# A change to a kernel

A Trainium2 kernel in raw Bass. Each change is traced through the code before it is run; then its result is given, and at the end why.

## The inputs

From the reference program:

~~~python
kernel_name = 'mk_flamingo_gated_d2_seqx_r2_f53e9f'
~~~

The reference program's inputs, by name, type and shape:

~~~text
x: float32 [8, 512, 512]
ctx_1024: float32 [8, 120, 512]
mask_BxS2_ik0: int32 [8, 120]
g_xattn: float32 [2]
g_ffn: float32 [2]
L0_xattn_W_q: float32 [512, 512]
L0_xattn_W_k: float32 [512, 512]
L0_xattn_W_v: float32 [512, 512]
L0_xattn_W_o: float32 [512, 512]
L0_ffn_Wc: float32 [512, 32, 4]
L0_ffn_bc: float32 [32, 4]
L0_ffn_W1: float32 [32, 4, 512, 32]
L0_ffn_b1: float32 [32, 4, 32]
L0_ffn_W2: float32 [32, 4, 512, 32]
L0_ffn_b2: float32 [32, 4, 512]
L1_xattn_Wq: float32 [512, 512]
L1_xattn_bq: float32 [512]
L1_xattn_Wk: float32 [512, 512]
L1_xattn_bk: float32 [512]
L1_xattn_Wv: float32 [512, 512]
L1_xattn_bv: float32 [512]
L1_xattn_Wo: float32 [512, 512]
L1_xattn_bo: float32 [512]
L1_ffn_W_r: float32 [512, 512]
L1_ffn_W_k: float32 [512, 512]
L1_ffn_W_v: float32 [512, 512]
L1_ffn_mu_r: float32 [512]
L1_ffn_mu_k: float32 [512]
~~~

## The kernel

This version passes the check below. Parts that the changes do not touch are left out, as marked.

~~~python
from collections import namedtuple
from contextlib import ExitStack
import concourse.bass as bass
import numpy as np
from concourse import mybir
ALU = mybir.AluOpType
ACT = mybir.ActivationFunctionType
AX = mybir.AxisListType
F32 = mybir.dt.float32
F32R = mybir.dt.float32r
I32 = mybir.dt.int32
P = 128
B, T, D = 8, 512, 512
S2 = 120
H, DK = 16, 32
C = D // P
NT = T // P
HJ = P // DK
# ... lines 19 to 68 left out
class Place:
    def __init__(self, nc, start, end):
        self.nc, self.here, self.end, self.at = nc, start, end, {}
    def __call__(self, name, shape, dt=F32):
        at = -(-self.here // 32) * 32
        self.here = at + 4 * int(np.prod(shape[1:]))
        assert self.here <= self.end, (name, self.here - self.end)
        self.at[name] = at
        return self.nc.alloc_sbuf_tensor_at(name, shape, dt, offset=at)
    def over(self, name, shape, other, dt=F32):
        return self.nc.alloc_sbuf_tensor_at(name, shape, dt, offset=self.at[other])
# ... lines 80 to 102 left out
def three_passes(pe, out, lhs, rhs, ready=None, begun=False):
    for c in range(C):
        if ready is not None:
            ready(c)
        (ah, al), (bh, bl) = lhs(c), rhs(c)
# ... lines 108 to 111 left out
def keys_and_values(nc, sb, sem, bank, ctx_t, weights, biases, mask, mask_t, x, kh_d, kl_d, v_d, norms_d, following):
    N = B * S2
# ... lines 114 to 117 left out
    wh, wl = [a for a, _ in w_hl], [a for _, a in w_hl]
# ... lines 119 to 123 left out
    vo = sb("kv_vo", [S2, NV, D + 1])
    bk, bv, bv_hl, low_row = sb("kv_bk", [P, C]), sb("kv_bv", [2, D]), sb("kv_bv_hl", [P, D], F32R), sb("kv_low_row", [2, 1])
    one, ones = sb("kv_one", [P, S2]), sb("kv_ones", [P, S2], F32R)
    warm = sb("kv_warm", [P, D], F32R)
    mcol_i, vm = sb("kv_mcol_i", [S2, B], I32), sb("kv_vm", [S2, B])
# ... lines 129 to 132 left out
    full = [sem(f"kv_full{i}") for i in range(NB)]
# ... lines 134 to 152 left out
    def sync(sp):
# ... lines 154 to 166 left out
        def store_v(lay, u):
            n = 8 * lay + u
            sp.wait_ge(v_done, n + 1)
            sp.dma_start(v_d[lay][u * S2:(u + 1) * S2, :], vo[:, n % NV, :]).then_inc(v_st[n % NV], 16)
# ... lines 171 to 241 left out
    def scalar(act):
# ... lines 243 to 253 left out
        for n, (lay, kind, u) in enumerate(units):
# ... lines 255 to 259 left out
            if kind == "v" and lay:
# ... lines 261 to 264 left out
                act.activation(vo[:, k, 0:D], own_bank(n)[0:S2, :], ACT.Copy, scale=vm[:, u:u + 1]).then_inc(v_done, 1)
            else:
                act.wait_ge(full[n % NB], n // NB + 1)
                if kind == "v":
# ... lines 269 to 271 left out
                    act.activation(vo[:, k, 0:D], own_bank(n)[0:S2, :], ACT.Copy).then_inc(v_done, 1)
# ... lines 273 to 285 left out
    def vector(dve):
# ... lines 287 to 291 left out
        def mask_tables():
# ... lines 293 to 295 left out
            steps.link(dve.tensor_reduce(share[:, :], held[:, :].rearrange("p (b s) -> p b s", s=S2), AX.X, ALU.add))
# ... lines 297 to 301 left out
            steps.link(dve.tensor_tensor(vm[:, :], vm[:, :], empty[0:S2, :], ALU.max))
# ... lines 303 to 327 left out
        for n, (lay, kind, u) in enumerate(units):
# ... lines 329 to 356 left out
            if n in MEANS:
                for c in MEANS[n]:
                    ins = dve.tensor_reduce(mean[:, c], craw[:, c].rearrange("p (b s) -> p b s", s=S2), AX.X, ALU.add)
# ... lines 360 to 363 left out
            if n in FILLS:
                c = FILLS[n]
                by_batch = lambda a: a.rearrange("p (b s) -> p b s", s=S2)
                if c:
                    dve.wait_ge(filled, c)
                steps.link(dve.tensor_tensor(by_batch(fill[:, :]), by_batch(dropped[:, :]),
                                             mean[:, c].unsqueeze(2).broadcast_to([P, B, S2]), ALU.mult))
# ... lines 371 to 384 left out
    def tensor(pe):
        pe.wait_ge(warmed, 1)
        for _ in range(WARM):
            pe.matmul(bank[7][:, :], warm[:, 0:P], warm[:, :], start=True, stop=True)
        for n, (lay, kind, u) in enumerate(units):
# ... lines 390 to 410 left out
            else:
                cols = slice(u * S2, (u + 1) * S2)
                if lay:
                    pe.wait_ge(bv_done, 1)
                    pe.matmul(own_bank(n)[0:S2, :], ones[:, :], bv_hl[:, :], start=True, stop=False)
                last = three_passes(pe, own_bank(n)[0:S2, :],
# ... lines 417 to 422 left out
    def banks_read(pe, left):
        pe.wait_ge(k_lo, 16 - left)
    return Engines(sync, gpsimd, scalar, vector, tensor), banks_read
class Tiles:
    def __init__(self, nc, before, rooms):
        self.nc, self.rooms, self.places = nc, rooms, {}
        self.before = {name: at for place in before for name, at in place.at.items()}
    @property
    def at(self):
        return {name: at for place in self.places.values() for name, at in place.at.items()}
# ... lines 433 to 439 left out
    def over(self, name, shape, other, dt=F32):
        return self.nc.alloc_sbuf_tensor_at(name, shape, dt, offset=self.at[other])
class Uses:
    def __init__(self, before, turn, last, after=(), first=None):
        self.before, self.turn, self.last, self.after = before, turn, last, after
        self.first = turn if first is None else first
    def n(self, i, kind, k):
        known = i is None or isinstance(i, int)
        names = {None: self.before, 0: self.first, B - 1: self.last, B: self.after}.get(i, self.turn) \
            if known else self.turn
        at = [x for x, name in enumerate(names) if name == kind][k]
        if i is None:
            return at
        at += len(self.before)
        if known and i == 0:
            return at
        if known and i == B:
            return at + len(self.first) + len(self.turn) * (B - 2) + len(self.last)
        return i * len(self.turn) + (at + len(self.first) - len(self.turn))
# ... lines 459 to 477 stand in the diff
    TW = (("t", TB), ("w", W))
    MT = (("m", M), ("t", TB))
    FOUR = (*TW, ("v", V), ("m", M))
    n_ = lambda s: f"a{lay}_{s}"
    shapes = dict(
        wqh=([P, C, D], F32R), wql=([P, C, D], F32R), woh=([P, C, D], F32R), wol=([P, C, D], F32R),
        kl=([P, C, S2], F32R), mpick=([P, C, S2], F32R), kbd=([P, C, HJ * S2], F32R), vals=([S2, D + 1], F32),
        pick=([S2, H, DK], F32), bc=([P, C, P], F32R), mx=([P, NT, HJ, DK], F32), ident=([P, P], F32),
        mhalf=([P, NT], F32), gate=([P, 2], F32), part=([P, 1], F32), stats=([P, NT, 6], F32), mv=([P, NT, 2], F32),
        mark=([P, NT + 1], F32), ve=([P, NT], F32), rstd=([P, NT], F32), qh=([P, C, T], F32R), ql=([P, C, T], F32R),
        xth=([P, C, T], F32R), xtl=([P, C, T], F32R), pr=([S2, RING, T], F32), ath=([P, C, T], F32R),
        atl=([P, C, T], F32R), pvs=([P, C, T], F32), mt=([P, T], F32R), rs=([P, TQ], F32), rx=([P, TQ], F32R),
        xn=([P, NT, D], F32), x=([P, XS, NT, D] if route else [P, XS, X_SPAN // 4], F32), xr=([P, C, T], F32), mr=([P, 2 * T], F32), wch=([P, C, ES], F32R),
        wcl=([P, C, ES], F32R), bcol=([P, 1], F32), tie=([P, G], F32), lg=([P, T], F32), gmax=([P, GB], F32),
        perm=([P, T], F32), chosen=([P, NT, ES], F32), bq=([P, C], F32), bo=([P, D], F32), b2h=([ES, D], F32R), b2s=([ES, D], F32),
        b2l=([ES, D], F32R), rp=([ES, NT, GT, D], F32), permb=([ES, T], F32R), sums=([S2, H, DK], F32),
# ... lines 494 to 500 left out
    if route:
        allot(early, "wqh wql kl mpick kbd vals pick bc mx xr wch wcl bcol tie nstats nmv nmark nve nn mt " + small)
        allot(late, "qh ql xth xtl woh wol ath pvs atl rs rx lg gmax perm chosen pr xn x")
        allot(turned_place, "mr")
    else:
        allot(early, "wqh wql xth xtl rp xn permb b2h b2l bo x qh ql pvs woh wol pr ath atl kbd kl mpick vals pick bc b2s mx "
                     "mt rs rx sums bq " + small)
    wqh, wql, woh, wol, kl, mpick, kbd, v, pick, bc, mx, ident, mhalf, gate, part, stats, mv, mark, ve, rstd, qh, ql, \
        xth, xtl, pr, ath, atl, pvs, mt, rs, rx, xn, xs = (tile[n] for n in (
            "wqh wql woh wol kl mpick kbd vals pick bc mx ident mhalf gate part stats mv mark ve rstd qh ql xth xtl pr ath "
# ... lines 511 to 524 left out
    blank = xr[:, 0, :] if route else late.over(n_("blank"), [P, C * P], n_("bc"))[:, :]
    picks = blank[:, 0:C * S2].rearrange("p (c s) -> p c s", c=C)
    xn_0 = None if route else late.over(n_("xn_0"), [P, NT, D], n_("ql"))
    names = ("s0", "s1", "s2", "s3", "v", "w", "t", "m")
    bank = dict(zip(names, eight))
    full, free = {k: sem(n_("full_" + k)) for k in names}, {k: sem(n_("free_" + k)) for k in names}
# ... lines 531 to 540 left out
    normed, step = sem(n_("normed")), sem(n_("step"))
# ... lines 542 to 552 left out
    last_turn = lambda i: isinstance(i, int) and i == B - 1
    first_turn = lambda i: isinstance(i, int) and i == 0
    next_to_last = lambda i: isinstance(i, int) and i == B - 2
    prior = lambda i: None if first_turn(i) else i - 1
# ... lines 557 to 567 left out
    def load_x(sp, j, sem_=x_in):
# ... lines 569 to 572 left out
    def load_keys(sp, j):
        cols = bass.ds(j * S2, S2)
        src = io["kh"].rearrange("(c j p) s -> j p c s", p=DK, j=HJ)
        for a in range(HJ):
            sp.dma_start(f(kbd[a * DK:(a + 1) * DK, :, a * S2:(a + 1) * S2]), src[a][:, :, cols])\
              .then_inc(kbd_in, 16)
        sp.dma_start(f(kl[:, :, :]), rows(io["kl"])[:, :, cols]).then_inc(k_in, 16)
    def load_v(sp, j):
        sp.dma_start(v[:, :], io["v"][bass.ds(j * S2, S2), :]).then_inc(v_in, 16)
# ... lines 582 to 595 left out
    def load_weights(sp):
# ... lines 597 to 599 left out
        sp.dma_start(bcol[:, :], io["bc"].rearrange("(p a) -> p a", a=1)).then_inc(c_in, 16)
# ... lines 601 to 611 left out
    def spread_rows(pool, steps, q):
        rows_of = blank.rearrange("p (g j i) -> p g j i", g=C, j=HJ)
        for d in range(2):
            steps.link(pool.affine_select(out=rows_of, in_=rows_of, compare_op=ALU.not_equal, fill=1.0,
                                          base=-DK * q - d, pattern=[[-2 * HJ, C], [-2, HJ], [0, DK]],
# ... lines 617 to 623 left out
    def constants(pool, n):
# ... lines 625 to 639 left out
        if n == 8:
            steps.link(pool.tensor_copy(bc[:, :, :], blank.rearrange("p (g n) -> p g n", g=C)))
            steps.link(pool.memset(picks, 0.0))
            for j in range(HJ):
                steps.link(pool.affine_select(out=picks, in_=picks, compare_op=ALU.not_equal, fill=1.0,
                                              base=-DK * j, pattern=[[-1, C], [0, S2]], channel_multiplier=1))
# ... lines 646 to 650 left out
    def spread_tables(pool):
        steps = Steps(pool, fchain, CONST_STEPS[0][1] - 1)
        steps.link(pool.memset(picks, 0.0))
        for j in range(HJ):
            steps.link(pool.affine_select(out=picks, in_=picks, compare_op=ALU.not_equal, fill=1.0, base=-DK * j,
                                          pattern=[[-1, C], [0, S2]], channel_multiplier=1))
# ... lines 657 to 660 left out
        steps.link(pool.tensor_copy(bc[:, :, :], blank.rearrange("p (g n) -> p g n", g=C)))
# ... lines 662 to 684 left out
            eng.tensor_tensor(lo[:, c], raw[:, c], f(hi[:, c]), ALU.subtract).then_inc(w_lo[i], 1)
    def first_norm(pool, j, cs):
        by_token = mr[:, :].rearrange("q (p a t) -> q a t p", a=2, t=NT)
        mean, rstd_ = by_token[:, 0], by_token[:, 1]
        of = lambda c: xr[:, c].rearrange("q (t p) -> q t p", p=P)
        for c in cs:
            pool.wait_ge(xr_in, 32 * (j + 1))
            pool.tensor_tensor(of(c), of(c), mean, ALU.subtract).then_inc(centred, 1)
        for c in cs:
            pool.wait_ge(centred, C * j + c + 1)
            pool.tensor_tensor(of(c), of(c), rstd_, ALU.mult).then_inc(scaled, 1)
    def first_norm_high(act, j, cs=range(C)):
        for c in cs:
            act.wait_ge(scaled, C * j + c + 1)
            act.activation(xth[:, c], xr[:, c], ACT.Copy).then_inc(xt_hi, 1)
    def first_norm_low(dve, j, cs=range(C)):
# ... lines 701 to 714 stand in the diff
            sp.wait_ge(front.cleared, 1)
            load_x(sp, 0)
        if u == 7:
            load_perm(sp, 0)
            sp.dma_start(b2[:, :], io["b2"]).then_inc(w_in[2], 16)
            load_gates(sp)
            sp.dma_start(bq[:, :], io["bq"]).then_inc(c_in, 16)
        if u == HALF_U:
            front.half_written(sp)
            for t in range(NT):
                load_experts(sp, 0, t)
            load_query_weight(sp)
        if u == HALF_U + 2:
            sp.wait_ge(const, 2)
            load_keys(sp, 0)
            sp.dma_start(bo[:, :], io["bo"].partition_broadcast(P)).then_inc(bo_in, 16)
# ... lines 731 to 741 left out
    def sync(sp):
# ... lines 743 to 757 left out
            sp.wait_ge(free["t"], TB.n(i, "chosen", 0) + 1)
            sp.dma_start(io["chosen"][:, bass.ds((i - 1) * NT, NT)], chosen[:, :, :]).then_inc(chosen_st, 16)
        def turn(i):
            last, tail = last_turn(i), route and not first_turn(i)
            ahead = not last and not (isinstance(i, int) and i == B - 2)
            if route and last:
                for k, uses in WV:
                    sp.wait_ge(full[k], uses.n(B - 2, "q", 1) + 1)
                sp.wait_ge(xn_st, 16 * (B - 2))
                sp.wait_ge(chosen_st, 16 * (B - 2))
                sp.wait_ge(x_st, 16 * (B - 3))
                after[0].load_ahead(sp, 0)
            if merge and next_to_last(i):
                sp.wait_ge(full["t"], TB.n(i, "merge", 0) + 1)
                after[0].load_x(sp, 0)
            if merge and last:
                sp.wait_ge(x_st, 16 * (B - 2))
# ... lines 775 to 781 stand in the diff
                store_normed(i)
            if route and ahead:
                sp.wait_ge(xt_lo, C * (i + 2))
                if tail:
                    sp.sem_inc(step, 1)
                    sp.wait_ge(norm_st, 16 * i)
                    sp.sem_inc(step, 1)
                load_turned(sp, i + 2)
            if merge and ahead:
                for k, uses in TW:
                    sp.wait_ge(full[k], uses.n(i, "merge", 1) + 1)
                load_perm(sp, i + 2)
                for t in range(NT):
# ... lines 795 to 801 stand in the diff
                    sp.wait_ge(x_st, 16 * i)
                    sp.sem_inc(step, 1)
                    sp.wait_ge(x_in, 16 * i)
                    sp.sem_inc(step, 1)
                load_x(sp, i + XS - 1)
            if merge and ahead:
                if not first_turn(i):
                    sp.wait_ge(x_st, 16 * i)
                    sp.sem_inc(step, 1)
                sp.wait_ge(x_in, 16 * (i + 2))
                sp.sem_inc(step, 1)
                load_x(sp, i + 2)
            if not last:
                sp.wait_ge(full["v"], V.n(i, "pv", 3) + 1)
                load_v(sp, i + 1)
            if merge and next_to_last(i):
                for k, uses in WV:
# ... lines 819 to 821 left out
            if route and ahead_by(i, 3):
                sp.wait_ge(nrstd_done, i + 1)
                sp.sem_inc(step, 1)
                sp.dma_start(io["norms"][i + 3], nn[:, :, :]).then_inc(norm_st, 16)
            if tail:
                store_perm(i)
                if last:
                    sp.wait_ge(xn_st, 16 * (B - 1))
                    after[0].load_ahead(sp, 1)
                else:
                    store_chosen(i)
            for k, uses in WV:
                sp.wait_ge(free[k], uses.n(i, "o", 1) + 1)
                sp.sem_inc(step, 1)
            sp.dma_start(tokens(io["x_out"][i]), xs[:, place_of(i)]).then_inc(x_st, 16)
        sp.wait_ge(const, 4)
        turns(sp, turn, XS - 1 if route else 2, 2)
        if route:
# ... lines 840 to 846 stand in the diff
        sp.wait_ge(x_st, 16 * B)
    def gpsimd(pool):
        if merge:
            constants(pool, 0)
        else:
            low_parts(pool, 1)
        def power(count):
            pool.wait_ge(ve_done, count + 1)
            pool.tensor_tensor(rstd[:, :], ve[:, :], mhalf[:, :], ALU.pow).then_inc(rstd_done, 1)
        def add_bias(j):
            pool.wait_ge(normed, NT * (j + 1))
            for t in range(NT):
                pool.tensor_tensor(xs[:, place_of(j), t], xs[:, place_of(j), t], bo[:, :], ALU.add)\
                    .then_inc(bo_added, 1)
        def add_experts_bias(j, ts):
            if isinstance(j, int) and j == 2 and 0 in ts:
                pool.wait_ge(b2_in, 16)
# ... lines 864 to 867 left out
        def weigh_sums(i):
            pool.wait_ge(v_in, 16 * (i + 1))
            pool.tensor_tensor(sums[:, :, :].rearrange("s h r -> s (h r)"), pick[:, :, :].rearrange("s h r -> s (h r)"),
                               v[:, D:D + 1].broadcast_to([S2, H * DK]), ALU.mult).then_inc(sums_done, 1)
# ... lines 872 to 878 left out
        def turn(i):
            last = last_turn(i)
            if route and not first_turn(i):
# ... lines 882 to 897 left out
            if merge and first_turn(i):
# ... lines 899 to 917 left out
    def scalar(act, step_of=None):
        def turned_high(i, cs):
            for c in cs:
                k, use = turned(i, c)
                act.wait_ge(full[k], use + 1)
                act.activation(xth[:, c], bank[k][:, :], ACT.Copy).then_inc(xt_hi, 1)
        def second_norm(i, cs):
            for c in cs:
                k, uses = TW[c % 2]
                act.wait_ge(full[k], uses.n(i, "ln2", c // 2) + 1)
# ... lines 928 to 944 left out
        def begin(act, n):
            if n == 45:
                act.wait_ge(c_in, 16 * 4)
                act.activation(gate[:, :], gate[:, :], ACT.Tanh).then_inc(gated, 1)
            if n in QUERIES_AFTER:
                queries(None, QUERIES_AFTER[n])
            if n == EARLY_NORM:
                first_norm_high(act, 1)
            if n == BEGUN:
                negated_max(None)
            if n == SCORED:
                for h in range(HJ):
                    k = f"s{h}"
                    act.wait_ge(full[k], S.n(None, "score", -1) + 1)
                    act.activation(pr[:, h % RING, :], bank[k][0:S2, :], ACT.Exp, scale=SCALE).then_inc(free[k], 1)
        if route and step_of is not None:
            return begin(act, step_of)
# ... lines 962 to 969 stand in the diff
                   .then_inc(free[k], 1)
            def values(g):
                act.wait_ge(full["v"], V.n(i, "pv", g) + 1)
                act.activation(pvs[:, g], bank["v"][:, :], ACT.Copy).then_inc(free["v"], 1)
            for h in range(HJ if route and first_turn(i) else 0, 8):
                exp(h)
            values(0)
            if merge and last:
                after[0].transposed(act, None, (0, 1))
            for h in range(8, 12):
                exp(h)
            values(1)
            if tail:
                second_norm(i, (0, 1))
            if merge and last:
                after[0].transposed(act, None, (2, 3))
# ... lines 986 to 990 left out
            if tail:
                second_norm(i, (2, 3))
            if first_turn(i):
                output_weights_high(act)
            if merge and not last:
                turned_high(i, range(C))
            if merge and last:
                after[0].mixes_high(act, 0, 0, (2, 3))
            values(3)
            if merge and last:
                after[0].high_parts(act, 0)
            if not last:
                queries(i, (0,))
            if merge and first_turn(i):
                for of in (2, 3):
                    front.written(act, of)
# ... lines 1007 to 1013 stand in the diff
            if not last:
                queries(i, (2,))
            if route and last:
                after[0].evict_act(act, 0, 1, range(4))
            if tail:
                choices_out(i)
            if not last:
                queries(i, (3,))
                if route and ahead_by(i, 2):
                    first_norm_high(act, i + 2)
                negated_max(i)
            if merge and last:
                after[0].tanh_gate(act)
                after[0].high_parts(act, 1)
                after[0].mixes_high(act, 0, 1)
        def behind(act, p):
# ... lines 1030 to 1057 left out
    def vector(dve, step_of=None):
# ... lines 1059 to 1071 left out
        def later_statistics(i):
            steps = Steps(dve, nchain, NCHAIN * i)
            if first_turn(i):
# ... lines 1075 to 1081 left out
        def later_variance(i):
# ... lines 1083 to 1087 left out
            if not first_turn(i):
# ... lines 1089 to 1110 left out
        def turned_low(i, j, cs):
            for c in cs:
                k, _ = turned(i, c)
# ... lines 1114 to 1132 left out
        def maxima(i, r, ts=range(NT)):
            for t in ts:
                k, use = max_bank(i, r, t)
                dve.wait_ge(full[k], use + 1)
                dve.tensor_reduce(mx[:, t, :, r], bank[k][:, 0:HJ * S2].rearrange("p (a s) -> p a s", a=HJ),
# ... lines 1138 to 1200 left out
        def turn(i):
            last, tail = last_turn(i), route and not first_turn(i)
            steps = Steps(dve, dchain, BEFORE if first_turn(i) else BEFORE + FIRST + TURN * (i - 1))
# ... lines 1204 to 1215 left out
            elif not last:
# ... lines 1217 to 1219 left out
                if first_turn(i):
# ... lines 1221 to 1226 left out
            else:
                dve.wait_ge(x_st, 16 * (B - 2))
                after[0].mixes_first(dve, 0)
            dve.wait_ge(full["m"], M.n(i, "sum", 0) + 1)
            steps.link(dve.reciprocal(rs[:, :], bank["m"][:, 0:TQ]))
            steps.link(dve.tensor_copy(rx[:, :], rs[:, :]))
            dve.scalar_tensor_tensor(out=rx[:, :], in0=f(rx[:, :]), scalar=part[:, 0:1], in1=rs[:, :],
                                     op0=ALU.mult, op1=ALU.add).then_inc(free["m"], 1)
            if route and ahead_by(i, 3):
                later_variance(i)
            if merge and next_to_last(i):
                after[0].variance_first(dve)
            if tail and not last:
                choose(steps, i)
            if not last:
                queries(j, (0,))
# ... lines 1243 to 1249 stand in the diff
                choose(steps, i)
            if not last:
                queries(j, (1, 2))
                maxima(i, 0)
                maxima(i, 1, (0, 1))
                queries(j, (3,))
                maxima(i, 1, (2, 3))
                maxima(i, 2)
            for t in range(NT):
                k, uses = WV[t % 2]
                if merge and next_to_last(i) and t == NT - 1:
                    dve.wait_ge(bo_added, NT * B)
                    after[0].norm_first(dve)
                dve.wait_ge(full[k], uses.n(i, "o", t // 2) + 1)
                if t == 0:
                    if merge:
                        dve.wait_ge(x_in, 16 * (i + 1))
                        dve.wait_ge(bo_added, NT * (i + 1))
                if route and first_turn(i) and t == 0:
# ... lines 1269 to 1293 left out
    def tensor(pe, banks_read=None, step_of=None):
        def first_norm(i, cs):
            pe.wait_ge(normed, NT * (1 if i is None else i + 2))
            for c in cs:
                k, use = turned(i, c)
                pe.wait_ge(free[k], use)
# ... lines 1300 to 1304 left out
        def second_norm(i, cs):
            pe.wait_ge(normed, NT * i)
            for c in cs:
                k, uses = TW[c % 2]
                pe.wait_ge(free[k], uses.n(i, "ln2", c // 2))
# ... lines 1310 to 1313 left out
        def first_ready(i):
            def ready(c):
                if route:
                    pe.wait_ge(xt_lo, C * (0 if i is None else i + 1) + c + 1)
                else:
                    k, use = turned(i, c)
                    pe.wait_ge(free[k], use + 1)
            return ready
        def second_ready(i):
            return lambda c: pe.wait_ge(free[TW[c % 2][0]], TW[c % 2][1].n(i, "ln2", c // 2) + 1)
# ... lines 1324 to 1327 left out
            three_passes(pe, bank[k][:, :], lambda c: (wqh[:, c, cols], wql[:, c, cols]),
                         lambda c: (xth[:, c, :], xtl[:, c, :]),
                         first_ready(i) if m == 0 else None).then_inc(full[k], 1)
        def max_tile(i, j, r, t):
            k, use = max_bank(i, r, t)
            pe.wait_ge(free[k], use)
            if t == 0:
                pe.wait_ge(q_hi, C * j + r + 1)
            pe.matmul(bank[k][:, 0:HJ * S2], qh[:, r, t * P:(t + 1) * P], kbd[:, r, :], start=True, stop=True)\
              .then_inc(full[k], 1)
        def max_rows(i):
            for t in range(NT):
                k, use = max_bank(i, C - 1, t)
                pe.wait_ge(free[k], use + 1)
            pe.wait_ge(free["t"], TB.n(i, "mt", 0))
            for t in range(NT):
                last = pe.transpose(bank["t"][:, t * P:(t + 1) * P], mx[:, t].rearrange("p a m -> p (a m)"),
# ... lines 1345 to 1366 stand in the diff
                pe.wait_ge(permb_in, 16 * (j + 1))
            pe.wait_ge(free[k], uses.n(i, "merge", t // 2))
            out, cols = bank[k], slice(t * P, (t + 1) * P)
            biased = i is not None and not first_turn(i)
            if biased:
                pe.wait_ge(rp_biased, GT * (NT * (i - 1) + t + 1))
            else:
                pe.matmul(out[:, :], permb[:, cols], b2h[:, :], start=True, stop=False, skip_group_check=True)
                pe.matmul(out[:, :], permb[:, cols], b2l[:, :], start=False, stop=False, skip_group_check=True)
                pe.wait_ge(rp_in[t], 16 * GT * (j + 1))
            for a in range(GT):
                col = t * P + a * G
                last = pe.matmul(out[a * G:(a + 1) * G, :], f(permb[:, col:col + G]), rp[:, t, a, :],
                                 start=biased, stop=True, skip_group_check=True)
            last.then_inc(full[k], 1)
        def behind(pe, p):
            if p == 20:
# ... lines 1384 to 1391 left out
            if p in MAXIMA_AT:
                r, ts = MAXIMA_AT[p]
                if p == min(MAXIMA_AT):
                    pe.wait_ge(kbd_in, 16 * HJ)
# ... lines 1396 to 1408 left out
        def begin(pe, n):
            if n == min(QUERIES_AFTER):
                pe.wait_ge(w_lo[0], C)
            if n in MAXIMA_AFTER:
                if n == min(MAXIMA_AFTER):
                    pe.wait_ge(kbd_in, 16 * HJ)
# ... lines 1415 to 1426 left out
        if step_of is not None:
            return begin(pe, step_of) if route else behind(pe, step_of)
        if route:
            banks_read(pe, 1)
        def logits(i):
            pe.wait_ge(free["t"], TB.n(i, "logits", 0))
            three_passes(pe, bank["t"][:, :], lambda c: (wch[:, c, :], wcl[:, c, :]),
                         lambda c: (ath[:, c, :], atl[:, c, :]), second_ready(i)).then_inc(full["t"], 1)
        def choices(i):
            pe.wait_ge(permed, i)
            pe.wait_ge(free["t"], TB.n(i, "chosen", 0))
            for t in range(NT):
                last = pe.transpose(bank["t"][:, t * ES:(t + 1) * ES], perm[:, t * P:(t + 1) * P], ident[:, :])
            last.then_inc(full["t"], 1)
        def turn(i):
            last_, tail = last_turn(i), route and not first_turn(i)
# ... lines 1443 to 1449 stand in the diff
                    if merge:
                        pe.wait_ge(sums_done, i + 1)
                for h in range(HJ * g, HJ * (g + 1)):
                    for q in range(C):
                        ins = pe.matmul(bank["m"][q * DK:(q + 1) * DK, 0:TQ], sums[:, h, :],
                                        pr[:, h % RING, q * TQ:(q + 1) * TQ], start=(h == 0), stop=(h == H - 1),
                                        skip_group_check=True)
                if g == C - 1:
                    ins.then_inc(full["m"], 1)
                pe.wait_ge(free["v"], V.n(i, "pv", g))
                for a in range(HJ):
                    h = HJ * g + a
                    ins = pe.matmul(bank["v"][a * DK:(a + 1) * DK, :], v[:, h * DK:(h + 1) * DK],
                                    pr[:, h % RING, :], start=True, stop=True)
# ... lines 1464 to 1470 stand in the diff
                        at = slice(q * DK, (q + 1) * DK)
                        ins = pe.matmul(bank[f"s{q}"][:, g * TQ:(g + 1) * TQ], bc[at, g, :], rx[at, :], start=True,
                                        stop=True)
                        if g == C - 1:
                            ins.then_inc(full[f"s{q}"], 1)
            if merging:
                merge_tile(i, i + 1, 0)
                merge_tile(i, i + 1, 1)
            scores(i, i, 1)
            if merging:
                merge_tile(i, i + 1, 2)
            values(0)
            if merging:
                merge_tile(i, i + 1, 3)
            if merge and last_:
                pe.wait_ge(free["t"], TB.n(B - 2, "mt", 0) + 1)
                pe.wait_ge(free["w"], W.n(B - 2, "o", 1) + 1)
                after[0].transposes(pe, None, (0, 1))
            scores(i, i, 2)
            values(1)
            if merge and last_:
                after[0].transposes(pe, None, (2, 3))
            if tail:
                second_norm(i, (0, 1))
            scores(i, i, 3)
            values(2)
            if tail:
                second_norm(i, (2, 3))
            if merging:
                first_norm(i, range(C))
            values(3)
            if route and last_:
                after[0].gather(pe, 0, 0)
            if tail:
                pe.wait_ge(e_lo, 1)
                logits(i)
            if route and first_turn(i):
                banks_read(pe, 0)
            if not last_:
                queries(i, 0)
            if route and last_:
                after[0].emptied(pe, 0, 0)
            spread()
# ... lines 1514 to 1520 stand in the diff
                queries(i, 2)
            if tail and not last_:
                choices(i)
            if not last_:
                pe.wait_ge(kbd_in, 16 * HJ * (i + 2))
                for t in range(NT):
                    max_tile(i, i + 1, 0, t)
                queries(i, 3)
                for t in range(NT):
                    max_tile(i, i + 1, 1, t)
            if first_turn(i):
                pe.wait_ge(w_lo[1], C)
            if merge and last_:
                after[0].banks_back(pe)
            for t in range(NT):
                k, uses = WV[t % 2]
                if route and last_ and t == 1:
                    choices(i)
                    after[0].emptied(pe, 0, 1)
                pe.wait_ge(free[k], uses.n(i, "o", t // 2))
                out, cols = bank[k][:, :], slice(t * P, (t + 1) * P)
                pe.wait_ge(a_lo, C * i + t + 1)
                for m in range(C):
                    pe.matmul(out, ath[:, m, cols], woh[:, m, :], start=(m == 0), stop=False)
                    pe.matmul(out, ath[:, m, cols], wol[:, m, :], start=False, stop=False)
                    ins = pe.matmul(out, atl[:, m, cols], woh[:, m, :], start=False, stop=(m == C - 1))
                    if m == C - 1:
                        ins.then_inc(full[k], 1)
                    if not last_:
                        if t < 2:
                            max_tile(i, i + 1, 2 + t, m)
                        if t == NT - 2 and m == 1:
                            max_rows(i)
                        if t == NT - 2 and m == 3:
                            scores(i, i + 1, 0)
# ... lines 1556 to 1562 stand in the diff
            after[0].gather(pe, 0, 4)
            second_norm(B, range(C))
            after[0].gather(pe, 0, 5)
            logits(B)
            after[0].gather(pe, 0, 6)
            choices(B)
            pe.wait_ge(free["t"], TB.n(B, "chosen", 0) + 1)
            after[0].gather(pe, 0, 7, xn)
    def banks_free(pe):
        for k, uses in WV:
            pe.wait_ge(free[k], uses.n(B - 1, "o", 1) + 1)
    if merge:
        return Engines(sync, gpsimd, scalar, vector, tensor), banks_free, ident, mhalf, \
            Behind(load_behind, lambda act, k: scalar(act, k), lambda dve, k: vector(dve, k),
                   lambda pe, k: tensor(pe, None, k))
    ahead = Ahead(load_weights, load_first, load_first_keys, load_second, load_output_weight, constants, first_norm, query_weights_high, query_weights_low,
                  first_norm_high, first_norm_low,
                  lambda act, n: scalar(act, n), lambda dve, n: vector(dve, n), lambda pe, n: tensor(pe, None, n))
    return Engines(sync, gpsimd, scalar, vector, tensor), ahead
def experts(nc, sb, sem, eight, io, behind):
    XQ = NTILE // 4
    WG, WE = EK // 4, 4 * EJ
    SETS, TS = NTILE // 4, 4
# ... lines 1586 to 1614 left out
    def use(n, a):
# ... lines 1616 to 1658 left out
    def sync(sp):
        for c in range(C):
            for s in range(SETS):
                for a in range(4):
                    b, n = use(SETS * c + s, a)
# ... lines 1664 to 1688 left out
    def gathered(c, s, a):
        b, _ = use(SETS * c + s, a)
# ... lines 1691 to 1696 left out
    def evict_act(act, c, s, banks):
        block_read(act, c, s)
        for a in banks:
            b, n = use(SETS * c + s, a)
# ... lines 1701 to 1703 left out
    def evict_dve(dve, c, s, banks):
        block_read(dve, c, s)
        for a in banks:
            b, n = use(SETS * c + s, a)
# ... lines 1708 to 1765 left out
    def emptied(pe, c, s):
        for a in range(4):
            b, n = use(SETS * c + s, a)
            pe.wait_ge(g_free[b], n + 1)
    def gather(pe, c, s, tokens=None):
# ... lines 1771 to 1774 left out
        for a in range(4):
            b, n = use(SETS * c + s, a)
            pe.wait_ge(g_free[b], n)
        for t in range(TS):
            for a in range(4):
                rows = slice(a * G, (a + 1) * G)
                b, _ = use(SETS * c + s, a)
                lhs = xc[c % 2][rows, TS * s + t, :] if tokens is None else tokens[rows, t, 0:P]
                ins = pe.matmul(gbank[b][:, t * ES:(t + 1) * ES], lhs,
# ... lines 1784 to 1786 left out
    def tensor(pe):
# ... lines 1788 to 1802 left out
        def results(p):
# ... lines 1804 to 1811 left out
            for a in range(EJ):
                rows, (q, c) = slice(a * EF, (a + 1) * EF), divmod(a, 2)
                b, _ = result_bank(p, q)
# ... lines 1815 to 1831 left out
    def clear(pool, numbers):
        b, n = use(2 * SETS, 0)
# ... lines 1834 to 1853 left out
def feed_forward(nc, tile, sem, eight, ident, mhalf, io):
# ... lines 1855 to 1860 left out
    def out_use(i, t):
        return 3 * i + 1 + t // 2 + (0 if last_turn(i) else 1)
    last_turn = lambda i: isinstance(i, int) and i == B - 1
# ... lines 1864 to 1879 left out
    bank = {k: eight[i] for k, i in BANK.items()}
    full, free = {k: sem(k + "_full") for k in BANK}, {k: sem(k + "_free") for k in BANK}
# ... lines 1882 to 1911 left out
    def first_token(pool):
        for k in TURN_BANK[2:4]:
            pool.sem_inc(full[k], 1)
            pool.sem_inc(free[k], 1)
# ... lines 1916 to 1922 left out
    def transposed(act, i, chunks=range(C)):
        for c in chunks:
            k, use = turned(i, c)
            act.wait_ge(full[k], use + 1)
# ... lines 1927 to 1947 left out
    def mixes(dve, steps, i, j, a, chunks=range(C)):
        for c in chunks:
            if a == 0:
                k, use = turned(i, c)
                dve.wait_ge(free[k], use + 1)
# ... lines 1953 to 1969 left out
    def transposes(pe, i, chunks=range(C)):
        pe.wait_ge(xn_done, NT * (1 if i is None else i + 2))
        for c in chunks:
            k, use = turned(i, c)
            pe.wait_ge(free[k], use)
# ... lines 1975 to 1980 left out
    def sync(sp):
        def turn(i):
            if not isinstance(i, int):
                sp.wait_ge(x_st, 16 * i)
                sp.sem_inc(stored, 1)
                sp.wait_ge(xn_done, NT * (i + 2))
                load_x(sp, i + 2)
            if last_turn(i):
# ... lines 1989 to 2002 left out
    def gpsimd(pool):
        def turn(i):
            if not last_turn(i):
# ... lines 2006 to 2011 left out
            if not last_turn(i):
# ... lines 2013 to 2017 left out
    def scalar(act):
        def turn(i):
# ... lines 2020 to 2031 left out
            if not last_turn(i):
# ... lines 2033 to 2036 left out
            for t in range(NT):
# ... lines 2038 to 2042 left out
                if not last_turn(i) and t < 2:
                    mixes_high(act, i + 1, 0, (2 + t,))
            if not last_turn(i):
# ... lines 2046 to 2050 left out
    def vector(dve):
# ... lines 2052 to 2055 left out
        def turn(i):
            steps = Steps(dve, dchain, BEFORE + TURN * i)
            if not last_turn(i):
# ... lines 2059 to 2066 left out
            if not last_turn(i):
# ... lines 2068 to 2073 left out
            for t in range(NT):
                dve.wait_ge(free[f"f_r{t % 2}"], 2 * i + t // 2 + 1)
                if last_turn(i) and t == NT - 1:
                    for h, cols in enumerate(HALVES):
                        k, use = half_bank(h)
                        dve.wait_ge(full[k], use + 1)
                        dve.scalar_tensor_tensor(out=tmp[:, t % 2, cols], in0=th[:, t, cols], scalar=1.0,
                                                 in1=bank[k][:, 0:D // 2], op0=ALU.add, op1=ALU.mult).then_inc(free[k], 1)
                        dve.wait_ge(free[k], use + 1)
# ... lines 2083 to 2093 left out
                if t == 0 and not last_turn(i):
# ... lines 2095 to 2100 left out
    def tensor(pe, banks_read):
        pe.wait_ge(w_lo[0], C)
        def turn(i):
# ... lines 2104 to 2109 left out
            banks_read(pe)
            if not last_turn(i):
# ... lines 2112 to 2121 left out
            for t in range(NT):
                cols = slice(t * P, (t + 1) * P)
                if last_turn(i) and t == NT - 1:
                    for h, of in enumerate(HALVES):
                        k, use = half_bank(h)
                        pe.wait_ge(free[k], use)
# ... lines 2128 to 2139 left out
def build(nc, a, out):
    def dram(name, shape, dt=F32):
        return nc.dram_tensor(name, shape, dt).ap()
    N = B * S2
# ... lines 2144 to 2151 left out
    first = dict(x=a["x"], x_t=a["x_t"], norms=norms_d, wq=a["q0"], wo=a["o0"], gate=a["g_xattn"][0:1],
                 gate_before=a["g_ffn"][0:1], wc=a["wc"], bc=a["bc"], tie=a["tie"], kh=kh_d[0], kl=kl_d[0],
# ... lines 2154 to 2158 left out
    with ExitStack() as ctx:
        eight = [ctx.enter_context(nc.psum_tensor(f"b{i}", [P, 512], F32)) for i in range(8)]
# ... lines 2161 to 2171 left out
        kv, banks_read = keys_and_values(nc, Place(nc, split, top), sem, eight, a["ctx_t"],
# ... lines 2173 to 2181 left out
        with nc.Block() as block:
            @block.sync
            def _(sp):
# ... lines 2185 to 2190 left out
            def _(pool):
# ... lines 2192 to 2197 left out
            def _(act):
# ... lines 2199 to 2204 left out
            def _(dve):
# ... lines 2206 to 2211 left out
            def _(pe):
                kv.tensor(pe)
                l0.tensor(pe, banks_read)
# ... lines 2215 to 2219 left out
def kernel(**inputs):
# ... lines 2221 to 2226 left out
    arrays = dict(
        x=g["x"], x_t=g["x"].transpose(0, 2, 1), ctx_t=g["ctx_1024"].reshape(B * S2, D).T, mask=g["mask_BxS2_ik0"], mask_t=g["mask_BxS2_ik0"].T,
        g_xattn=g["g_xattn"], g_ffn=g["g_ffn"],
        q0=g["L0_xattn_W_q"].T, k0=g["L0_xattn_W_k"].T, v0=g["L0_xattn_W_v"].T, o0=g["L0_xattn_W_o"].T,
        wc=g["L0_ffn_Wc"].reshape(D, ES), bc=g["L0_ffn_bc"].reshape(ES),
# ... lines 2232 to 2249 left out
~~~

## The check

Each version is built for the chip and then run in the instruction-level simulator with its race detector on. The run must end, and the outputs must be finite and agree with the reference within bounds. A version can fail by a data race, a semaphore race, a deadlock, NaN or inf, wrong values, a read of memory that it has not written, or a refusal by the build. The simulator fills memory that was never written with NaN and refuses most reads of bytes that still belong to an earlier tile. The race detector takes semaphore waits and drains, with what follows from them, as order. Queue order serves between TensorE's matmuls and transposes, except in the row-tile case below; on another engine it does not order a compute instruction's write after an earlier compute instruction's read, whatever the distance. It also counts as data races, when nothing orders them, two engines on one PSUM bank and 32-partition quadrant, reads included; two matmuls from different row tiles of one tiling mode into one bank and quadrant; and two Pool instructions in which different Q7 cores both read or both write the same 16 partitions, the cores being counted from each operand's start partition. A wait on an engine's compute instruction covers its earlier compute instructions. Most reads of SBUF or PSUM bytes last written under another tensor's name are refused, padding included.

## Change 1, to the kernel above

~~~diff
--- before.py
+++ after.py
@@ -459,19 +459,25 @@
 def attention(nc, lay, io, early, late, sem, eight, after, front=None, turned_place=None):
     route, merge = lay == 0, lay == 1
     if route:
+        FIFTH = 2
         S = Uses(["score"], ["score"] * 3 + ["bc"] + ["max"] * C + ["score"], ["score"] * 3 + ["bc"])
+        S3 = Uses(["score"], ["score"] * 2 + ["bc"] + ["max"] * C + ["score"], ["score"] * 2 + ["bc"])
         V = Uses(["q"] * 2, ["pv"] * C + ["q"] * 2 + ["o"] * 2, ["pv"] * C + ["o"] * 2)
-        W = Uses(["q"] * 2, ["ln2"] * 2 + ["q"] * 2 + ["o"] * 2, ["ln2"] * 2 + ["o"] * 2, ["ln2"] * 2,
-                 ["q"] * 2 + ["o"] * 2)
+        W = Uses(["q"] * 2, ["score"] + ["ln2"] * 2 + ["q"] * 2 + ["o"] * 2, ["score"] + ["ln2"] * 2 + ["o"] * 2, ["ln2"] * 2,
+                 ["score"] + ["q"] * 2 + ["o"] * 2)
         TB = Uses(["max"] * 8 + ["mt"], ["ln2"] * 2 + ["logits", "chosen", "mt"], ["ln2"] * 2 + ["logits", "chosen"],
                   ["ln2"] * 2 + ["logits", "chosen"], ["mt"])
     else:
+        FIFTH = 3
         S = Uses(["score"], ["score"] * 3 + ["ln1", "bc"] + ["max"] * C + ["score"],
                  ["score"] * 3 + ["bc"])
+        S3 = Uses(["score"], ["score"] * 2 + ["ln1", "bc"] + ["max"] * C + ["score"],
+                  ["score"] * 3 + ["bc"])
         V = Uses(["ln1"] + ["q"] * 2, ["pv"] * C + ["q"] * 2 + ["o"] * 2, ["pv"] * C + ["o"] * 2)
-        W = Uses(["merge"] * 2 + ["ln1"] + ["q"] * 2, ["merge"] * 2 + ["q"] * 2 + ["o"] * 2, ["o"] * 2)
+        W = Uses(["merge"] * 2 + ["ln1"] + ["q"] * 2, ["merge"] * 2 + ["score"] + ["q"] * 2 + ["o"] * 2, ["o"] * 2)
         TB = Uses(["merge"] * 2 + ["ln1"] + ["max"] * 8 + ["mt"], ["merge"] * 2 + ["mt"], [])
     M = Uses(([] if route else ["ln1"]) + ["max"] * 8, ["sum"], ["sum"])
+    SB = (S, S, S, S3)
     XS = 3 if merge else 5
     TQ = T // 4
     WV = (("w", W), ("v", V))
@@ -701,14 +707,21 @@
         for c in cs:
             dve.wait_ge(xt_hi, C * j + c + 1)
             dve.tensor_tensor(xtl[:, c], xr[:, c], f(xth[:, c]), ALU.subtract).then_inc(xt_lo, 1)
+    def score_bank(i, g, b):
+        fifth = not (merge and last_turn(i))
+        if g == FIFTH and b == HJ - 1 and fifth:
+            return "w", W.n(i, "score", 0)
+        if g == 0:
+            return f"s{b}", SB[b].n(i, "score", -1)
+        return f"s{b}", SB[b].n(i, "score", g - 1 - (b == HJ - 1 and g > FIFTH and fifth))
     def max_bank(i, r, t):
         if i is None:
             k, uses = MT[t % 2]
             return k, uses.n(None, "max", 2 * r + t // 2)
-        return f"s{t}", S.n(i, "max", r)
+        return f"s{t}", SB[t].n(i, "max", r)
     def turned(i, c):
         if i is not None:
-            return f"s{c}", S.n(i, "ln1", 0)
+            return f"s{c}", SB[c].n(i, "ln1", 0)
         return FOUR[c][0], FOUR[c][1].n(None, "ln1", 0)
     def load_behind(sp, u):
         if u is None:
@@ -775,7 +788,7 @@
                 sp.wait_ge(full["v"], V.n(i, "pv", 3) + 1)
                 after[0].load_weight(sp, 1)
                 after[0].load_x(sp, 1)
-                sp.wait_ge(full["s3"], S.n(i, "bc", 0) + 1)
+                sp.wait_ge(full["s3"], S3.n(i, "bc", 0) + 1)
                 after[0].load_weight(sp, 2)
             if tail:
                 sp.wait_ge(normed, NT * i)
@@ -795,7 +808,10 @@
                     load_experts(sp, i + 2, t)
             if not last:
                 for b in range(HJ):
-                    sp.wait_ge(full[f"s{b}"], S.n(i, "score", 2) + 1)
+                    k, use = score_bank(i, C - 1, b)
+                    sp.wait_ge(full[k], use + 1)
+                    if b == HJ - 2:
+                        sp.sem_inc(step, 1)
                 load_keys(sp, i + 1)
             if route and ahead_by(i, XS - 1):
                 if tail:
@@ -840,7 +856,7 @@
             sp.wait_ge(normed, NT * B)
             store_normed(B)
             sp.wait_ge(xn_st, 16 * B)
-            sp.wait_ge(full["s3"], S.n(B - 1, "bc", 0) + 1)
+            sp.wait_ge(full["s3"], S3.n(B - 1, "bc", 0) + 1)
             after[0].load_ahead(sp, 2)
             store_perm(B)
             sp.wait_ge(perm_st, 16 * B)
@@ -962,8 +978,9 @@
         def turn(i):
             last, tail = last_turn(i), route and not first_turn(i)
             def exp(h):
-                g, k = h // HJ, f"s{h % HJ}"
-                act.wait_ge(full[k], (S.n(i, "score", g - 1) if g else S.n(prior(i), "score", -1)) + 1)
+                g = h // HJ
+                k, use = score_bank(i if g else prior(i), g, h % HJ)
+                act.wait_ge(full[k], use + 1)
                 if g >= 2:
                     act.wait_ge(full["v"], V.n(i, "pv", g - 2) + 1)
                 act.activation(pr[:, h % RING, :], bank[k][0:S2, :], ACT.Exp, scale=SCALE)\
@@ -1007,7 +1024,7 @@
             if route and last:
                 after[0].evict_act(act, 0, 0, range(4))
             for q in range(C):
-                act.wait_ge(free[f"s{q}"], S.n(i, "bc", 0) + 1)
+                act.wait_ge(free[f"s{q}"], SB[q].n(i, "bc", 0) + 1)
                 act.activation(quarter(ath, q), quarter(pvs, q), ACT.Copy).then_inc(a_hi, 1)
                 if not last and q == 1:
                     queries(i, (1,))
@@ -1243,7 +1260,7 @@
             dve.wait_ge(free["v"], V.n(i, "pv", C - 1) + 1)
             for q in range(C):
                 k, part_of = f"s{q}", quarter(pvs, q)
-                dve.wait_ge(full[k], S.n(i, "bc", 0) + 1)
+                dve.wait_ge(full[k], SB[q].n(i, "bc", 0) + 1)
                 dve.tensor_tensor(part_of, bank[k][:, :].rearrange("p (g n) -> p g n", g=C), part_of, ALU.mult)\
                    .then_inc(free[k], 1)
             if route and last:
@@ -1345,22 +1362,23 @@
                                     ident[:, :])
             last.then_inc(full["t"], 1)
         def scores(i, j, g):
-            use = S.n(i, "score", g - 1)
             if g == 0:
                 pe.wait_ge(k_in, 16 * (j + 1))
                 for k, uses in WV:
                     pe.wait_ge(free[k], uses.n(i, "q", 1) + 1)
             for b in range(HJ):
-                pe.wait_ge(free[f"s{b}"], use)
+                k, use = score_bank(i, g, b)
+                pe.wait_ge(free[k], use)
             for n, rhs in enumerate((qh[:, g], ql[:, g], qh[:, g], mt[:, :])):
                 if g == 0 and n == 3:
                     pe.wait_ge(free["t"], TB.n(i, "mt", 0) + 1)
                 for b in range(HJ):
                     at = slice(b * DK, (b + 1) * DK)
                     lhs = kbd[at, g, b * S2:(b + 1) * S2] if n < 2 else (kl if n == 2 else mpick)[at, g, :]
-                    ins = pe.matmul(bank[f"s{b}"][0:S2, :], lhs, rhs[at], start=(n == 0), stop=(n == 3))
+                    k, _ = score_bank(i, g, b)
+                    ins = pe.matmul(bank[k][0:S2, :], lhs, rhs[at], start=(n == 0), stop=(n == 3))
                     if n == 3:
-                        ins.then_inc(full[f"s{b}"], 1)
+                        ins.then_inc(full[k], 1)
         def merge_tile(i, j, t):
             k, uses = TW[t % 2]
             if t == 0:
@@ -1443,7 +1461,8 @@
             merging = merge and not last_
             def values(g):
                 for b in range(HJ):
-                    pe.wait_ge(free[f"s{b}"], (S.n(i, "score", g - 1) if g else S.n(prior(i), "score", -1)) + 1)
+                    k, use = score_bank(i if g else prior(i), g, b)
+                    pe.wait_ge(free[k], use + 1)
                 if g == 0:
                     pe.wait_ge(free["m"], M.n(i, "sum", 0))
                     pe.wait_ge(v_in, 16 * (i + 1))
@@ -1464,7 +1483,7 @@
                 ins.then_inc(full["v"], 1)
             def spread():
                 for g in range(C):
-                    pe.wait_ge(free[f"s{g}"], S.n(i, "bc", 0))
+                    pe.wait_ge(free[f"s{g}"], SB[g].n(i, "bc", 0))
                 pe.wait_ge(free["m"], M.n(i, "sum", 0) + 1)
                 for g in range(C):
                     for q in range(C):
@@ -1514,7 +1533,7 @@
             if route and last_:
                 pe.wait_ge(free["v"], V.n(i, "pv", C - 1) + 1)
                 for g in range(2):
-                    pe.wait_ge(free[f"s{g}"], S.n(i, "bc", 0) + 1)
+                    pe.wait_ge(free[f"s{g}"], SB[g].n(i, "bc", 0) + 1)
                 after[0].gather(pe, 0, 1)
             if not last_:
                 queries(i, 1)
@@ -1556,7 +1575,7 @@
         turns(pe, turn)
         if route:
             for g in range(2, 4):
-                pe.wait_ge(free[f"s{g}"], S.n(B - 1, "bc", 0) + 1)
+                pe.wait_ge(free[f"s{g}"], SB[g].n(B - 1, "bc", 0) + 1)
             pe.wait_ge(free["v"], V.n(B - 1, "o", 1) + 1)
             after[0].gather(pe, 0, 2)
             after[0].gather(pe, 0, 3)
~~~

### Trace

1. Hunks in order.
   - Uses tables: `FIFTH` is 2 (route) or 3 (merge). `S3` is a table for bank s3 with one score fewer per turn, except in merge's last turn. `W` gains a "score" use. `SB = (S, S, S, S3)`.
   - `score_bank` is new; `max_bank` and `turned` now take `SB[..]`.
   - Sync: `full["s3"]` is compared with `S3` (merge last turn, and after the route turns). `load_keys` waits through `score_bank`, with an extra `sem_inc(step, 1)`.
   - Act: `exp` uses `score_bank`; the `ath` copies wait on `SB[q]`.
   - DVE: the `bc` wait uses `SB[q]`.
   - PE: `scores`, `values`, `spread`, and the two waits before `gather` use the new tables. Score tile b=3 of group FIFTH goes to bank w, rows 0:120, 512 columns.

2. Numbering of s3, route. A middle turn on PE uses s3 for group 1, group 3, bc, four max tiles, then group 0 of the next turn; group 2 went to w. `S3.turn` is score, score, bc, max x4, score. `score_bank` gives group 1 index 0. Group 3 gets 3-1-1 = 1. Group 0 gets -1, the trailing score. The last turn has score x2 and bc, with group 3 again at index 1. All match.

3. Numbering of s3, merge. A middle turn uses groups 1 and 2 (indices 0 and 1), then ln1, bc, max x4 and score. Group 3 is on w. PE issues `first_norm` after `values(2)`, and its wait on `free["s3"]` equals the ln1 index, so it needs exp of group 2 done. In the last turn `fifth` is False, so group 3 is index 3-1-0 = 2, and `S3.last` holds three scores and bc. Match.

4. Numbering of w, route. The order in a tail turn is `scores(i, i, 2)`, `values(1)`, `second_norm(i, (0, 1))`, later `(2, 3)`, queries, then o tiles t=0 and t=2. `W.turn` is score, ln2 x2, q x2, o x2: seven. The first turn has no ln2, and the fifth argument of `Uses` is score, q x2, o x2: five. With before = 2, turn 0 score is 2, o second is 6, and turn 1 score is 7*1 + (0+2) + 5 - 7 = 7. Contiguous. The last turn (five uses: score, ln2 x2, o x2) starts at 49+2-2 = 49; turn 6 starts at 42 and ends at 48. `after` starts at 2+5+42+5 = 54, following 49..53. Correct.

5. Numbering of w, merge. Tiles t=1 and t=3 of `merge_tile` use w. Tile 3 is issued after `values(0)`, before `scores(i, i, 3)`, so merge x2, score, q x2, o x2 is the true order. Before has 5, turn 7, and the last turn starts at 5+49 = 54 after turn 6's 47..53. The last turn has no merging and no fifth score. There w belongs to `after[0].transposes`, which follows the wait `free["w"], W.n(B - 2, "o", 1) + 1`. That count becomes 54, all uses through turn 6.

6. Could w be overwritten while read? `scores` waits `pe.wait_ge(free[k], use)` for every b before the first matmul. For route turn 1 that is free w >= 7, the second o of turn 0 consumed. For merge it demands merge tile 3 read. `exp` does `.then_inc(free[k], 1)` with k = "w". The next ln2 or q on w waits for a count which now includes that use: `second_norm` prints `uses.n(i, "ln2", c // 2)`; the body of `queries` is left out, but its uses are looked up by name elsewhere. `values(g)` waits for the same bank's use + 1 before reading `pr`. Closed.

7. Bank and row-tile rules. Tile b uses rows 32b..32b+31, and the four b values still go to four distinct banks: s0, s1, s2, w. The four accumulation steps n=0..3 recompute k through `score_bank`, so they stay in one bank with start only at n=0. The Trainium skill's PSUM page says `first_mm` clears the bits of the whole bank in the written quadrants; no other group is open in w, because merge tile 3 or the last o has been read out. Afterwards q and o matmuls begin their own group, or biased merges use `start=biased`. No row-tile collision appears, since a semaphore separates every user of w.

8. Does the earlier wait on w close a cycle? Route: `scores(2)` needs DVE to consume o tile t=2 of the previous turn. That comes after maxima already issued by PE before that tile. PE's next work (scores 1, values 0) depends on Act, whose previous turn needs no later PE work. `second_norm` shortly after already waited for the same bank. Merge: `scores(3)` needs merge tile 3 read. PE's `first_norm` waits `normed >= NT*(i+2)` before `values(3)`, so the merged rows must already be handled without `full["m"]` of this turn. What remains is whether, in the first merge turn, the reader waits for Act's `output_weights_high`, issued after exp(15), which now needs w. Those DVE lines are left out (1217 to 1226), so this cannot be settled; `elif not last` comes ahead of the inner `if first_turn(i)`, and nothing printed makes such a wait.

9. Act order. Route: exp(8..11) precede `values(1)` and `second_norm(i, (0, 1))`, which matches PE: score on w, then ln2. `scores(3)` on s3 needs the free from exp(7), already earlier on Act. Merge: exp(15) precedes `turned_high` and `queries(i, (0,))`; PE issues score 3, then ln1, then q. No inversion.

10. prior and symbolic turns. `exp` and `values` call `score_bank(i if g else prior(i), ...)`. For prior None, `last_turn(None)` is False and g=0 gives `n(None, "score", -1)` = 0 in both S and S3. For a symbolic i, prior is i-1, used only with S and S3, whose first turn equals the turn. The unequal first length in `W` is touched only with i itself, a middle turn. The unchanged `S.n(None, "score", -1)` in `begin` refers to the before list, identical in S and S3.

11. Sync `load_keys`. Group 3's full counts: route s0..s2 index 2 of S, s3 index 1 of S3; merge w score. The PSUM page says matmuls start and complete in program order, and all four must be met, so `kbd` and `kl` are idle before the reload; `max_tile` for i+1 comes after `kbd_in`. The added `sem_inc(step, 1)` sits between waits of different counts, as other `step` lines do; no printed line waits on `step`. It increments from the same queue only.

12. Semaphore order on `free["w"]`: incremented by Act for score, and by the readers of the other uses. Each use's matmul waits for the previous use's free, so increments of successive uses are chained through PE, and a target names one increment.

13. bc and the handover. `spread`, DVE, the `ath` copy, sync's `full["s3"]` and the waits before `gather` all take s3's own table. Route last turn: bc index 2 in S3 and 3 in S, each used for its own bank. The waits for g in (0, 1) and (2, 3) cover s0..s3 correctly.

14. Weighing. No miscount was found, nor any unordered reuse. The riskiest new access is the score matmul into w right after another reader's use; `pe.wait_ge(free[k], use)` with the new `W` closes it. The residue is a cycle through the unseen merge reader in layer 1's first turn, and other unseen lines still using `S` for s3. The forecast is a pass.

Verdict before the run: it passes the check (chance of passing: 80 in 100).

### Result

The version failed with a data race.

~~~text
PsumBankConflict: PSUM bank conflict (core 0): PE WRITE(b5) and the earlier DVE READ(b5) both use PSUM bank 5, partitions 0-31, and nothing orders them: the earlier instruction is DVE instruction #148 and engine PE is only synchronized with DVE instructions through #147.
Prior Instruction I-4100 : DVE TensorScalarPtr wait:S[kv_k_st0]>=160 out=[dt.float32r@kv_kl_123_set:[[1440, 128], [1, 480]]] in=[dt.float32@b5_set:[[512, 128], [1, 480]], dt.float32@kv_bk_125_set+3:[[4, 128], [1, 1]], dt.float32@kv_kh_122_set:[[1440, 128], [1, 480]]] op0=AluOpType.add reverse0=False op1=AluOpType.subtract reverse1=False apply_transpose=False is_tensor_scalar_addr=False is_scalar_tensor_tensor=True is_tensor_tensor_scan=False negate_second_output=False  update:S[kv_k_lo]++1
Current Instruction I-6869 :  PE Matmult out=[dt.float32@b5_set:[[512, 120], [1, 512]]] in=[dt.float32r@a0_qh_86_set+197632:[[2048, 32], [1, 512]], dt.float32r@a0_kbd_61_set+185640:[[1920, 32], [1, 120]]] start_tensor_calc=True stop_tensor_calc=False tile_size=(32, 128) tile_position=(96, 0) 
~~~

## Trying a fix

The message sets PE's write of `b5` against DVE's read #148, with PE synchronized only through #147. The write's `qh` offset, 197632 = 96*2048 + 2*512, and its tile position (96, 0) give group 2, b=3: change 1's new score on `w`. The read updates `kv_k_lo`: it belongs to `keys_and_values`, which `free["w"]` does not count. `banks_read(pe, 1)` before the turns waits for `k_lo` 15; `banks_read(pe, 0)`, for 16, comes only after `values(3)`, before `queries(i, 0)`. `score_bank` brought `w` in ahead of that second wait. Layer 0's first `scores(i, i, 2)` needs count 16 first. Moving the existing wait there also covers `queries`, and leaves `scores` 1 and `values(0)` unheld. No other printed use of `w` in that turn comes earlier.

~~~diff
--- before.py
+++ after.py
@@ -1506,4 +1506,6 @@
                 pe.wait_ge(free["w"], W.n(B - 2, "o", 1) + 1)
                 after[0].transposes(pe, None, (0, 1))
+            if route and first_turn(i):
+                banks_read(pe, 0)
             scores(i, i, 2)
             values(1)
@@ -1524,6 +1526,4 @@
                 pe.wait_ge(e_lo, 1)
                 logits(i)
-            if route and first_turn(i):
-                banks_read(pe, 0)
             if not last_:
                 queries(i, 0)
~~~

With `k_lo` at 16 before group 2's scores, DVE #148 is ordered before PE's first write of `w` in the turns; later PE work inherits the wait. The count is unchanged. A cycle would need the last key unit to depend on layer 0's later PE work, which is unlikely, as that unit belongs to the preceding stage. What remains is a second fault behind this one: a left-out reader of `w` or `s3`, or the first merge turn. A pass is likely. Chance of passing: 85 in 100.

The patched version passed the check.

The patched version passed, so the run confirms the hand-over of `w` and showed no deadlock or second fault; it was not run on a chip. The patch cures the fault and keeps the change whole. In layer 0's first turn that last read can no longer overlap PE's work from group 2's scores through `values(3)`, as it could before the change. With the score on `w`, PE's program order asks for that anyway, except for the first three matmuls of group 2, which write s0 to s2. That no cycle would arise was a guess at left-out key-stage lines.

## Why change 1 failed

The deciding rule is two engines on one bank and quadrant with nothing between them; it is in the message and the Trainium skill's PSUM page. Before the change, the wait ahead of `queries(i, 0)` was early enough, since `w` was not rewritten sooner in that turn.

That page says an overlap on the chip raises `PSUM_COLLISION` and mostly corrupts the read. An early matmul would also overwrite keys not yet read. Whether the two would meet in time is not run.

The trace in hindsight. Step 7 went wrong: "a semaphore separates every user of w". Only layer 0's own uses were counted, through `free["w"]`; that the earlier stage shares the eight banks was not checked. The same step's reason that "merge tile 3 or the last o has been read out" does not reach route turn 0, which follows neither. Step 6's "Closed" rests on the same assumption, and it took route turn 1, never turn 0, where the target is just 2. Step 14 repeats the error with "nor any unordered reuse" and with its claim that `pe.wait_ge(free[k], use)` closes the risk on `w`. Step 12's chain of increments holds for layer 0's own uses, and it says nothing of the earlier stage. No step visited `banks_read`.

The printed code showed the danger: one increment of 16 was left open until after `values(3)`. Before that point, turn 0 of the version before the change writes s0 to s3, `v` and, in `values`, `m`. By the `Uses` tables, the queries right after it use `v` and `w`. As `v` was already in use, `w` was likely the bank that the late wait guarded.

Recounting the `W` and `S3` indices gives the trace's numbers. Step 8's open question of a cycle in layer 1 was no fault: the patched version keeps that order and ran to its end.

To carry over. When a change gives a PSUM bank an earlier first use, find the wait that hands the bank over from the preceding stage and check that it still comes first; the stage's own free counter need not cover the earlier owner.
